# Splitting the first batch's vector-side downsampling pieces between ScalarE and VectorE through two PSUM banks

A Trainium2 kernel in raw Bass, reviewed for correctness before it was run.

## The reference

~~~python
import numpy as np
import jax
import jax.numpy as jnp
def _softmax(x, axis=-1):
    return jax.nn.softmax(x, axis=axis)
def _gelu(x):
    return jax.nn.gelu(x, approximate=True)
def _silu(x):
    return jax.nn.silu(x)
def _sigmoid(x):
    return jax.nn.sigmoid(x)
def _layernorm(x, axis=-1, eps=1e-5):
    m = jnp.mean(x, axis=axis, keepdims=True)
    v = jnp.var(x, axis=axis, keepdims=True)
    return (x - m) / jnp.sqrt(v + eps)
def _scatter_add(tgt, idx, src, axis=0):
    return tgt.at[idx].add(src)
def _segment_sum(src, seg, n):
    return jax.ops.segment_sum(src, seg, n)
kernel_name = 'mk_conv_seq_d1_conv_nchw256_448106'
def setup_inputs(seed: int = 0):
    np.random.seed(seed)
    _w = jnp.asarray
    def _rec_inputs():
        import jax
        import jax.numpy as jnp
        _gk = jax.random.key(seed)
        x = -0.0003929 + 0.9999 * jax.random.normal(jax.random.fold_in(_gk, 1), (4, 256, 128, 128), jnp.float32)
        return x
    x = _rec_inputs()
    def _L0_conv_setup():
        import jax, jax.numpy as jnp
        import numpy as np
        EPS = 1e-05
        def bilinear_resize(x, Ho, Wo):
            B, C, H, W = x.shape
            ys = jnp.linspace(0.0, H - 1.0, Ho)
            xs = jnp.linspace(0.0, W - 1.0, Wo)
            y0 = jnp.floor(ys).astype(jnp.int32)
            x0 = jnp.floor(xs).astype(jnp.int32)
            y1 = jnp.minimum(y0 + 1, H - 1)
            x1 = jnp.minimum(x0 + 1, W - 1)
            wy = (ys - y0).astype(x.dtype)[None, None, :, None]
            wx = (xs - x0).astype(x.dtype)[None, None, None, :]
            rows = x[:, :, y0, :] * (1 - wy) + x[:, :, y1, :] * wy
            return rows[:, :, :, x0] * (1 - wx) + rows[:, :, :, x1] * wx
        def conv1x1(x, w, b=None):
            y = jnp.einsum('bchw,oc->bohw', x, w)
            if b is not None:
                y = y + b[None, :, None, None]
            return y
        def bn(x, scale, bias):
            return x * (scale / jnp.sqrt(1.0 + EPS))[None, :, None, None] + bias[None, :, None, None]
        def att(x, q_w, q_b, k_w, k_b, v_w, v_b, gamma):
            B, C, H, W = x.shape
            N = H * W
            q = conv1x1(x, q_w, q_b).reshape(B, -1, N)
            k = conv1x1(x, k_w, k_b).reshape(B, -1, N)
            v = conv1x1(x, v_w, v_b).reshape(B, C, N)
            energy = jnp.einsum('bdi,bdj->bij', q, k)
            attn = jax.nn.softmax(energy, axis=-1)
            out = jnp.einsum('bcj,bij->bci', v, attn).reshape(B, C, H, W)
            return gamma * out + x
        def forward(x, conv1_w, bn1_s, bn1_b, q_w, q_b, k_w, k_b, v_w, v_b, att_gamma, bn2_s, bn2_b, conv2_w, bn3_s, bn3_b):
            B, C, H, W = x.shape
            shortcut = x
            out = bilinear_resize(x, H // 2, W // 2)
            out = jax.nn.relu(bn(conv1x1(out, conv1_w), bn1_s, bn1_b))
            out = att(out, q_w, q_b, k_w, k_b, v_w, v_b, att_gamma)
            out = jax.nn.relu(bn(out, bn2_s, bn2_b))
            out = bn(conv1x1(out, conv2_w), bn3_s, bn3_b)
            out = bilinear_resize(out, H, W)
            return jax.nn.relu(out + shortcut)
        key = jax.random.key(seed)
        ks = jax.random.split(key, 16)
        B, C, H, W = (4, 256, 128, 128)
        d = C // 8
        s = lambda k, shape, sc=0.05: jax.random.normal(k, shape, dtype=jnp.float32) * sc
        return {'x': jax.random.normal(ks[0], (B, C, H, W), dtype=jnp.float32), 'conv1_w': s(ks[1], (C, C)), 'bn1_s': jnp.ones((C,), jnp.float32), 'bn1_b': jnp.zeros((C,), jnp.float32), 'q_w': s(ks[2], (d, C)), 'q_b': jnp.zeros((d,), jnp.float32), 'k_w': s(ks[3], (d, C)), 'k_b': jnp.zeros((d,), jnp.float32), 'v_w': s(ks[4], (C, C)), 'v_b': jnp.zeros((C,), jnp.float32), 'att_gamma': jnp.float32(0.5), 'bn2_s': jnp.ones((C,), jnp.float32), 'bn2_b': jnp.zeros((C,), jnp.float32), 'conv2_w': s(ks[5], (C, C)), 'bn3_s': jnp.ones((C,), jnp.float32), 'bn3_b': jnp.zeros((C,), jnp.float32)}
    _L0_conv_all = _L0_conv_setup()
    _L0_conv_in = {k: v for k, v in _L0_conv_all.items() if k in ('conv1_w', 'bn1_s', 'bn1_b', 'q_w', 'q_b', 'k_w', 'k_b', 'v_w', 'v_b', 'att_gamma', 'bn2_s', 'bn2_b', 'conv2_w', 'bn3_s', 'bn3_b', )}
    del _L0_conv_all
    return {
        "x": x,
        "L0_conv_conv1_w": _L0_conv_in["conv1_w"],
        "L0_conv_bn1_s": _L0_conv_in["bn1_s"],
        "L0_conv_bn1_b": _L0_conv_in["bn1_b"],
        "L0_conv_q_w": _L0_conv_in["q_w"],
        "L0_conv_q_b": _L0_conv_in["q_b"],
        "L0_conv_k_w": _L0_conv_in["k_w"],
        "L0_conv_k_b": _L0_conv_in["k_b"],
        "L0_conv_v_w": _L0_conv_in["v_w"],
        "L0_conv_v_b": _L0_conv_in["v_b"],
        "L0_conv_att_gamma": _L0_conv_in["att_gamma"],
        "L0_conv_bn2_s": _L0_conv_in["bn2_s"],
        "L0_conv_bn2_b": _L0_conv_in["bn2_b"],
        "L0_conv_conv2_w": _L0_conv_in["conv2_w"],
        "L0_conv_bn3_s": _L0_conv_in["bn3_s"],
        "L0_conv_bn3_b": _L0_conv_in["bn3_b"],
    }
def reference(x, L0_conv_conv1_w, L0_conv_bn1_s, L0_conv_bn1_b, L0_conv_q_w, L0_conv_q_b, L0_conv_k_w, L0_conv_k_b, L0_conv_v_w, L0_conv_v_b, L0_conv_att_gamma, L0_conv_bn2_s, L0_conv_bn2_b, L0_conv_conv2_w, L0_conv_bn3_s, L0_conv_bn3_b):
    import jax
    import jax.numpy as jnp
    def _L0_conv_ref(x, conv1_w, bn1_s, bn1_b, q_w, q_b, k_w, k_b, v_w, v_b, att_gamma, bn2_s, bn2_b, conv2_w, bn3_s, bn3_b):
        import jax, jax.numpy as jnp
        import numpy as np
        EPS = 1e-05
        def bilinear_resize(x, Ho, Wo):
            B, C, H, W = x.shape
            ys = jnp.linspace(0.0, H - 1.0, Ho)
            xs = jnp.linspace(0.0, W - 1.0, Wo)
            y0 = jnp.floor(ys).astype(jnp.int32)
            x0 = jnp.floor(xs).astype(jnp.int32)
            y1 = jnp.minimum(y0 + 1, H - 1)
            x1 = jnp.minimum(x0 + 1, W - 1)
            wy = (ys - y0).astype(x.dtype)[None, None, :, None]
            wx = (xs - x0).astype(x.dtype)[None, None, None, :]
            rows = x[:, :, y0, :] * (1 - wy) + x[:, :, y1, :] * wy
            return rows[:, :, :, x0] * (1 - wx) + rows[:, :, :, x1] * wx
        def conv1x1(x, w, b=None):
            y = jnp.einsum('bchw,oc->bohw', x, w)
            if b is not None:
                y = y + b[None, :, None, None]
            return y
        def bn(x, scale, bias):
            return x * (scale / jnp.sqrt(1.0 + EPS))[None, :, None, None] + bias[None, :, None, None]
        def att(x, q_w, q_b, k_w, k_b, v_w, v_b, gamma):
            B, C, H, W = x.shape
            N = H * W
            q = conv1x1(x, q_w, q_b).reshape(B, -1, N)
            k = conv1x1(x, k_w, k_b).reshape(B, -1, N)
            v = conv1x1(x, v_w, v_b).reshape(B, C, N)
            energy = jnp.einsum('bdi,bdj->bij', q, k)
            attn = jax.nn.softmax(energy, axis=-1)
            out = jnp.einsum('bcj,bij->bci', v, attn).reshape(B, C, H, W)
            return gamma * out + x
        def forward(x, conv1_w, bn1_s, bn1_b, q_w, q_b, k_w, k_b, v_w, v_b, att_gamma, bn2_s, bn2_b, conv2_w, bn3_s, bn3_b):
            B, C, H, W = x.shape
            shortcut = x
            out = bilinear_resize(x, H // 2, W // 2)
            out = jax.nn.relu(bn(conv1x1(out, conv1_w), bn1_s, bn1_b))
            out = att(out, q_w, q_b, k_w, k_b, v_w, v_b, att_gamma)
            out = jax.nn.relu(bn(out, bn2_s, bn2_b))
            out = bn(conv1x1(out, conv2_w), bn3_s, bn3_b)
            out = bilinear_resize(out, H, W)
            return jax.nn.relu(out + shortcut)
        return forward(x, conv1_w, bn1_s, bn1_b, q_w, q_b, k_w, k_b, v_w, v_b, att_gamma, bn2_s, bn2_b, conv2_w, bn3_s, bn3_b)
    def _gn(v, G=32, eps=1e-5):
        B_, C_, H_, W_ = v.shape
        g = v.reshape(B_, G, C_ // G, H_, W_)
        m = jnp.mean(g, axis=(2, 3, 4), keepdims=True)
        s = jnp.var(g, axis=(2, 3, 4), keepdims=True)
        return ((g - m) / jnp.sqrt(s + eps)).reshape(v.shape)
    def _ln_c(v, eps=1e-6):
        m = jnp.mean(v, axis=1, keepdims=True)
        s = jnp.var(v, axis=1, keepdims=True)
        return (v - m) / jnp.sqrt(s + eps)
    def _ln_t(v, eps=1e-5):
        m = jnp.mean(v, axis=-1, keepdims=True)
        s = jnp.var(v, axis=-1, keepdims=True)
        return (v - m) / jnp.sqrt(s + eps)
    def _to_tokens(v):
        B_, C_, H_, W_ = v.shape
        return v.reshape(B_, C_, H_ * W_).transpose(0, 2, 1)
    def _from_tokens(t, like):
        B_, C_, H_, W_ = like.shape
        return t.transpose(0, 2, 1).reshape(B_, C_, H_, W_)
    x = _L0_conv_ref(x, L0_conv_conv1_w, L0_conv_bn1_s, L0_conv_bn1_b, L0_conv_q_w, L0_conv_q_b, L0_conv_k_w, L0_conv_k_b, L0_conv_v_w, L0_conv_v_b, L0_conv_att_gamma, L0_conv_bn2_s, L0_conv_bn2_b, L0_conv_conv2_w, L0_conv_bn3_s, L0_conv_bn3_b)
    return x
_drawn_inputs = setup_inputs
def setup_inputs(seed=0):
    import zlib
    import numpy as np
    out = dict(_drawn_inputs(seed))
    spreads = {'L0_conv_bn1_s': (1.0, 0.2),
     'L0_conv_bn1_b': (0.0, 0.1),
     'L0_conv_q_b': (0.0, 0.8),
     'L0_conv_k_b': (0.0, 0.8),
     'L0_conv_v_b': (0.0, 0.1),
     'L0_conv_bn2_s': (1.0, 0.2),
     'L0_conv_bn2_b': (0.0, 0.1),
     'L0_conv_bn3_s': (1.0, 0.2),
     'L0_conv_bn3_b': (0.0, 0.1)}
    factors = {'L0_conv_q_w': 8.0, 'L0_conv_k_w': 8.0}
    for name, (base, spread) in spreads.items():
        noise = np.random.default_rng([zlib.crc32(name.encode()), seed]).standard_normal(out[name].shape)
        drawn = base * np.exp(spread * noise) if base else spread * noise
        out[name] = jnp.asarray(drawn.astype(out[name].dtype))
    for name, factor in factors.items():
        out[name] = (out[name] * factor).astype(out[name].dtype)
    return out
~~~

## The kernel before

This version passed the check below.

Parts that the change does not touch are left out, as marked.

~~~python
import concourse.bass as bass
from concourse import mybir
from contextlib import ExitStack
F32 = mybir.dt.float32
F32R = mybir.dt.float32r
F16 = mybir.dt.float16
ACT = mybir.ActivationFunctionType
ALU = mybir.AluOpType
AX = mybir.AxisListType
B, C, H, D = 4, 256, 128, 32
S = H // 2
N = S * S
P = 128
CH = C // P
IB = 512
NB = N // IB
IT = IB // P
JT = N // P
JC = N // IB
EU = IT * JC
BR = IB // S
UR = 8
DR = 8
PIECES = 4
VB = 2
VU = JT // VB
LOG_P = 8.0
V_TOP = 2.0 ** 14
BN = 1.0 / (1.0 + 1e-5) ** 0.5
DN, UP = 6, 5
V_OF = (3, 2, 3, 2, 2, 2, 2, 2)
def attention_block_kernel(nc, x, w1, s1, b1, wq, bq, wk, bk, wv, bv, gamma, s2, b2, w2, s3, b3,
                           ident_d, down_w, up_w, out):
    with ExitStack() as ctx:
        def sb(name, shape, dt=F32):
            return ctx.enter_context(nc.sbuf_tensor(name, shape, dt))
        def bank(name):
            return ctx.enter_context(nc.psum_tensor(name, [P, 512], F32))
        def sem(name):
            return ctx.enter_context(nc.semaphore(name))
        xr = sb("xr", [P, NB, CH, BR, S])
        a = sb("a", [P, CH, N])
        ks = sb("ks", [P, N], F32R)
# ... lines 44 to 51 left out
        win = sb("win", [P, 2, CH, BR + 2, S])
        xres = sb("xres", [P, 4, UR, H])
        xin = sb("xin", [P, 2, DR, H])
        rd = sb("rd", [P, UR // 2 + 1, S])
        rt = sb("rt", [P, UR // 2, 2, S])
        y2 = sb("y2", [P, UR, S])
        cd = sb("cd", [P, UR, S + 1])
        ct = sb("ct", [P, UR, S, 2])
        dd = sb("dd", [P, DR // 2, S])
        w1t = sb("w1t", [P, CH, C])
        wvt = sb("wvt", [P, CH, C])
# ... lines 63 to 65 left out
        ident = sb("ident", [P, P])
        dw = sb("dw", [P, S])
        uw = sb("uw", [P, S, 2])
        par = sb("par", [P, 8, CH])
# ... lines 70 to 79 left out
        ones = sb("ones", [1, P])
        vg = sb("vg", [P, 4])
        rl = sb("rl", [P, IT])
        acc = [bank(f"acc{i}") for i in range(IT)]
        et = [bank(f"et{i}") for i in range(2)]
        emx = bank("emx")
        wrk = bank("wrk")
        dw_ld, par_ld, wts_ld = sem("dw_ld"), sem("par_ld"), sem("wts_ld")
        par_ok, wt_rdy, wt_ok, mem_ok, memv_ok = (sem(n) for n in ("par_ok", "wt_rdy", "wt_ok", "mem_ok", "memv_ok"))
        xin_ld = [sem(f"xin_ld{i}") for i in range(2)]
        xres_ld = [sem(f"xres_ld{i}") for i in range(4)]
        stored = [sem(f"stored{i}") for i in range(4)]
        down_p, down_v = sem("down_p"), sem("down_v")
        up_p, up_v = sem("up_p"), sem("up_v")
        up_added, up_relu = sem("up_added"), sem("up_relu")
        c1_rdy, c1_done = sem("c1_rdy"), sem("c1_done")
        qk_rdy, qk_hi, qk_done = sem("qk_rdy"), sem("qk_hi"), sem("qk_done")
        v_rdy, vh_rdy, v_done, vscale = sem("v_rdy"), sem("vh_rdy"), sem("v_done"), sem("vscale")
        amax_part, amax_rdy, bound_row, bound_one, bound_all = (
            sem(n) for n in ("amax_part", "amax_rdy", "bound_row", "bound_one", "bound_all"))
        qm_rdy, emx_rdy, emx_free, m_link, mt_rdy, m_rdy = (
            sem(n) for n in ("qm_rdy", "emx_rdy", "emx_free", "m_link", "mt_rdy", "m_rdy"))
        et_rdy, p_rdy, pl_rdy, pv_done = sem("et_rdy"), sem("p_rdy"), sem("pl_rdy"), sem("pv_done")
        acc_rdy, rl_rdy, acc_out, acc_out_v = sem("acc_rdy"), sem("rl_rdy"), sem("acc_out"), sem("acc_out_v")
        ot_rdy, ot_done, h_rdy = sem("ot_rdy"), sem("ot_done"), sem("h_rdy")
        cv_rdy, y_rdy = sem("cv_rdy"), sem("y_rdy")
        late_v = sem("late_v")
        def at_least(eng, s, value):
            if isinstance(value, int) and value <= 0:
                return
            eng.wait_ge(s, value)
        def walk(eng, enter, block, leave, last_apart=False):
# ... lines 112 to 122 left out
                with eng.Fori(1, B - 1) as b:
                    batch(b)
                batch(B - 1)
            else:
                with eng.Fori(1, B) as b:
                    batch(b)
        def held(eng, value):
            return value if isinstance(value, int) else eng.snap(value)
        def is_first(b):
            return isinstance(b, int) and b == 0
        def is_last(b, c):
            return isinstance(b, int) and b == B - 1 and c == NB - 1
        def up_pieces(b, n, c):
            for j in range(PIECES):
                back = 3 if j < 3 else 2
                g = b * NB + n
                if isinstance(g, int) and g < back:
                    continue
                wrap = c < back
                yield (j, g * PIECES - 11 + j, b - 1 if wrap else b, n + NB - back if wrap else n - back,
                       (c - back) % 2, (1 + j) % PIECES)
            if is_last(b, c):
                for j in range(PIECES, PIECES + MORE_LAST):
                    yield j, (NB * B - 1) * PIECES - 11 + j, b, n - 2, (n - 2) % 2, (1 + j) % PIECES
        def late_piece(u):
            chunk = u // PIECES
            return (u + 3) % 4, B - 1, chunk - (B - 1) * NB, chunk % 2, u % PIECES
        def xslot(j):
            return (j + 1) % 4
        def piece_rows(n, k):
            return k % 2, (n * (2 * BR) + (k // 2) * UR)
        def dram_rows(t, b, half, row, rows):
            v = t[bass.ds(b, 1), half * P:(half + 1) * P, bass.ds(row, rows), :]
            return v.rearrange("o p r c -> (o p) r c")
        def v_before(ck):
            return sum(V_OF[:ck])
        def p_before(ck):
            return PIECES * ck - v_before(ck)
        V_ALL, P_ALL = v_before(NB), p_before(NB)
        XRES_FIRST = [(V_ALL - s + 3) // 4 for s in range(4)]
# ... lines 163 to 168 left out
        def _(sp):
            sp.dma_start(dw[:], down_w.partition_broadcast(P)).then_inc(dw_ld, 16)
            def load_weights():
                sp.dma_start(ident[:], ident_d).then_inc(wts_ld, 16)
                for dst, t in ((osb[:, 0:2, :], w1), (osb[:, 2:4, :], wv), (hbuf[:, :, 0:C], w2)):
                    sp.dma_start(dst, t.rearrange("(o p) c -> p o c", p=P)).then_inc(wts_ld, 16)
                sp.dma_start(hbuf[0:D, 0, C:2 * C], wk).then_inc(wts_ld, 16)
                sp.dma_start(hbuf[0:D, 1, C:2 * C], wq).then_inc(wts_ld, 16)
            def load_parameters():
                n = 0
                for i, t in ((S1, s1), (B1, b1), (S2, s2), (B2, b2), (S3, s3), (B3, b3), (BV, bv)):
                    sp.dma_start(par[:, i, :], t.rearrange("(h p) -> p h", p=P), allow_slow_non_contiguous=True).then_inc(par_ld, 16)
                    n += 1
                for i, t in enumerate((bk, bk, bq, bq)):
                    sp.dma_start(qkb[i * D:(i + 1) * D, :], t.unsqueeze(1)).then_inc(par_ld, 16)
                    n += 1
                sp.dma_start(gam[:], gamma.partition_broadcast(P)).then_inc(par_ld, 16)
                sp.dma_start(uw[:], up_w.partition_broadcast(P)).then_inc(par_ld, 16)
                assert n + 2 == N_PAR
            for d in (*FIRST_LOADS, *(d for d in range(NB * PIECES) if d not in FIRST_LOADS)):
                ck, j = divmod(d, PIECES)
                if d == FIRST_LOADS[-1]:
                    load_weights()
                    load_parameters()
                src = dram_rows(x, 0, j % 2, (2 * ck + j // 2) * DR, DR)
                if j < V_OF[ck]:
                    i = v_before(ck) + j
                    at_least(sp, down_v, DN * (i - 3))
                    sp.dma_start(xres[:, i % 4], src).then_inc(xres_ld[i % 4], 16)
                else:
                    i = p_before(ck) + j - V_OF[ck]
                    at_least(sp, down_p, DN * (i - 1))
                    sp.dma_start(xin[:, i % 2], src).then_inc(xin_ld[i % 2], 16)
            def load_shortcut(j, u, b, n, k):
                half, row = piece_rows(n, k)
                s = xslot(j)
                uses = (u - s) // 4 if isinstance(u, int) else None
                at_least(sp, stored[s], (u - s) * 4 if uses is None else uses * 16)
                if isinstance(u, int) and u < 4:
                    sp.wait_ge(down_v, DN * V_ALL)
                sp.dma_start(xres[:, s], dram_rows(x, b, half, row, UR)).then_inc(xres_ld[s], 16)
            def enter(b):
                pass
            def blk(b, n, c):
                ups = {j: (u, ub, un, k) for j, u, ub, un, _, k in up_pieces(b, n, c)}
                for j in range(PIECES):
                    if not (isinstance(b, int) and b == B - 1):
                        i = n * PIECES + j
                        sp.wait_ge(down_p, down_count(b + 1, i - 1))
                        sp.dma_start(xin[:, j % 2], dram_rows(x, b + 1, j % 2, (n * 2 + j // 2) * DR, DR)).then_inc(
                            xin_ld[j % 2], 16)
                    if j in ups:
# ... lines 221 to 223 left out
            def leave(b):
                pass
            walk(sp, enter, blk, leave, last_apart=True)
            for u in range(LATE, PIECES * NB * B):
                j, ub, un, _, k = late_piece(u)
                load_shortcut(j, u, ub, un, k)
            for s in range(4):
                sp.wait_ge(stored[s], 16 * B * NB)
        def down_piece(eng, ops, s, count, src, tmp, dst, first_small_row):
            pair = src.rearrange("p (r two) c -> p r two c", two=2)
            even, odd = pair[:, :, 0, :], pair[:, :, 1, :]
            rw = dw[:, bass.ds(first_small_row, DR // 2)].unsqueeze(2).broadcast_to([P, DR // 2, H])
            cw = dw[:, :].unsqueeze(1).broadcast_to([P, DR // 2, S])
            cols = even.rearrange("p r (c two) -> p r c two", two=2)
            ops.tensor_tensor(odd, odd, even, ALU.subtract).then_inc(s, 1)
            eng.wait_ge(s, count + 1)
            ops.tensor_tensor(odd, odd, rw, ALU.mult).then_inc(s, 1)
            eng.wait_ge(s, count + 2)
            ops.tensor_tensor(even, even, odd, ALU.add).then_inc(s, 1)
            eng.wait_ge(s, count + 3)
            ops.tensor_tensor(tmp, cols[:, :, :, 1], cols[:, :, :, 0], ALU.subtract).then_inc(s, 1)
            eng.wait_ge(s, count + 4)
            ops.tensor_tensor(tmp, tmp, cw, ALU.mult).then_inc(s, 1)
            eng.wait_ge(s, count + 5)
            ops.tensor_tensor(dst, cols[:, :, :, 0], tmp, ALU.add).then_inc(s, 1)
        def up_chain(eng, ops, s, base, n, par_, k, buffers, added):
            rd_, rt_, y2_, cd_, ct_ = buffers
            half, q = k % 2, k // 2
            w = win[:, par_, half, q * (BR // 2):q * (BR // 2) + BR // 2 + 2, :]
            R = UR // 2
            ops.tensor_tensor(rd_, w[:, 1:R + 2, :], w[:, 0:R + 1, :], ALU.subtract).then_inc(s, 1)
            eng.wait_ge(s, base + 1)
            first = n * BR + q * R
# ... lines 257 to 262 left out
            mid = w[:, 1:R + 1, :].unsqueeze(2).broadcast_to([P, R, 2, S])
            ops.tensor_tensor(y2_.rearrange("p (r two) c -> p r two c", two=2), mid, rt_, ALU.add).then_inc(s, 1)
            eng.wait_ge(s, base + 3)
            ops.tensor_tensor(cd_[:, :, 1:S], y2_[:, :, 1:S], y2_[:, :, 0:S - 1], ALU.subtract).then_inc(s, 1)
            eng.wait_ge(s, base + 4)
            at_least(eng, up_added, added * 2)
# ... lines 269 to 323 left out
        def _(act):
            ops = nc.scalar
            def weights_of(s, t):
                act.wait_ge(et_rdy, s + 1)
                at_least(act, pv_done, s - 3)
                ops.activation(ph[:, t % 4, :], et[t % 2][:, :], ACT.Exp)
                ops.activation(et[t % 2][:, :], et[t % 2][:, :], ACT.Exp).then_inc(p_rdy, 1)
            def relu_h(chunk, half):
                act.wait_ge(ot_done, chunk * 2 + (half + 1))
                ops.activation(hbuf[:, half, :], hbuf[:, half, :], ACT.Relu, bias=par[:, B2, half:half + 1],
                               scale=par[:, S2, half:half + 1]).then_inc(h_rdy, 1)
            def bn3(chunk, par_, half, first, last):
                act.wait_ge(cv_rdy, chunk * 2 + (half + 1))
                if half == 0:
                    at_least(act, up_p, (chunk - 1) * (UP * PIECES))
                    at_least(act, y_rdy, chunk * 2)
                new, old = win[:, par_, half], win[:, 1 - par_, half]
                cv = wrk[:, :].rearrange("p (r c) -> p r c", c=S)
                jobs = [(new[:, 0:1, :], cv[:, 0:1, :])] if first else [(old[:, BR + 1:BR + 2, :], cv[:, 0:1, :])]
                if last:
                    jobs.append((new[:, BR + 1:BR + 2, :], cv[:, BR - 1:BR, :]))
                if not first:
                    ops.copy(new[:, 0, :], old[:, BR, :])
                for dst, src in jobs + [(new[:, 1:BR + 1, :], cv)]:
                    done = ops.activation(dst, src, ACT.Identity, bias=par[:, B3, half:half + 1], scale=par[:, S3, half:half + 1])
                done.then_inc(y_rdy, 1)
            def final_relu(j, i):
                act.wait_ge(up_added, i * 2 + 2)
                ops.activation(xres[:, xslot(j)], xres[:, xslot(j)], ACT.Relu).then_inc(up_relu, 1)
            def store(j, i, b, n, k):
                half, row = piece_rows(n, k)
                act.wait_ge(up_relu, i + 1)
                act.dma_start(dram_rows(out, b, half, row, UR), xres[:, xslot(j)]).then_inc(stored[xslot(j)], 16)
            act.wait_ge(par_ok, PAR_OPS)
            def conv1_out(b, ck, oh):
                u = 2 * ck + oh
                act.wait_ge(c1_rdy, b * (2 * NB) + (u + 1))
                ops.activation(a[:, oh, ck * IB:(ck + 1) * IB], acc[bank_of("conv1", u)][:, :], ACT.Relu,
                               bias=par[:, B1, oh:oh + 1], scale=par[:, S1, oh:oh + 1]).then_inc(c1_done, 1)
            def qk_high(b, ck):
                cs = slice(ck * IB, (ck + 1) * IB)
                act.wait_ge(qk_rdy, b * NB + (ck + 1))
                ps = acc[bank_of("qk", ck)]
                ops.activation(ks[0:2 * D, cs], ps[0:2 * D, :], ACT.Identity, bias=qkb[0:2 * D, :])
                ops.activation(qs[0:2 * D, cs], ps[2 * D:4 * D, :], ACT.Identity, bias=qkb[2 * D:4 * D, :])
                ops.activation(qs[2 * D:3 * D, cs], ps[2 * D:3 * D, :], ACT.Identity,
                               bias=qkb[2 * D:3 * D, :]).then_inc(qk_hi, 1)
            def values_high(b, v):
                if v == 0:
                    act.wait_ge(vscale, b * 4 + 4)
                act.wait_ge(v_rdy, b * VU + (v + 1))
                ops.activation(vh[:, v * VB:(v + 1) * VB, 0:C], acc[bank_of("values", v)][:, :].rearrange("p (j c) -> p j c", c=C),
                               ACT.Copy, scale=vg[:, 2:3]).then_inc(vh_rdy, 1)
            def enter(b):
                for kind, i in A_SEQUENCE:
                    if kind == "conv1":
                        conv1_out(b, i // 2, i % 2)
                        if i == 1 and not is_first(b):
                            for half in range(2):
                                relu_h(b * NB - 1, half)
                    elif kind == "qk":
                        qk_high(b, i)
                    elif kind == "values":
                        values_high(b, i)
                    elif kind == "energies":
                        weights_of(b * (NB * JT) + i, i)
            def blk(b, n, c):
                g = held(act, b * NB + n)
                s0 = held(act, g * JT)
                ups = {j: (u, ub, un, k) for j, u, ub, un, _, k in up_pieces(b, n, c)}
                before = {}
                if not (isinstance(g, int) and g < 3):
                    before = {j: (u, ub, un, k) for j, u, ub, un, _, k in
                              (up_pieces(b, n - 1, c - 1) if c else up_pieces(b - 1, NB - 1, NB - 1))}
                t_cv, t_relu = (T_CV_LAST, T_RELU_LAST) if is_last(b, c) else (T_CV, T_RELU if c < NB - 1 else T_RELU_7)
                for t in range(JT):
                    if c > 0 and t in (T_OT[0] + 2, T_OT[1] + 2):
                        relu_h(g - 1, T_OT.index(t - 2))
                    if t in (t_cv[0] + 1, t_cv[1] + 1) and not (isinstance(g, int) and g == 0):
                        bn3(g - 1, (c - 1) % 2, t_cv.index(t - 1), c == 1, c == 0)
                    if t in t_relu and t_relu.index(t) in ups:
                        final_relu(t_relu.index(t), ups[t_relu.index(t)][0])
                    if t - 1 in t_relu and t_relu.index(t - 1) in ups:
                        store(t_relu.index(t - 1), *ups[t_relu.index(t - 1)])
                    if t == T_RELU_BEFORE and 3 in before:
                        final_relu(3, before[3][0])
                    if t == T_RELU_BEFORE + 1 and 3 in before:
                        store(3, *before[3])
                    if t == JT - 1:
                        for it in range(IT - 1):
                            act.wait_ge(rl_rdy, g * IT + (it + 1))
                            ops.activation(osb[:, it, :], acc[it][:, 0:C], ACT.Copy, scale=rl[:, it:it + 1]).then_inc(acc_out, 1)
                    if t + AHEAD < JT or c < NB - 1:
                        weights_of(s0 + (t + AHEAD), (t + AHEAD) % JT)
# ... lines 418 to 433 left out
        def _(dve):
            ops = nc.vector
            ops.memset(qs[3 * D:P, :].bitcast(F32), 0.0).then_inc(memv_ok, 1)
            def transposed_weights():
                for i, dst in enumerate((w1t, wvt, w2t)):
                    dve.wait_ge(wt_rdy, i + 1)
                    ops.tensor_copy(dst[:].rearrange("p h c -> p (h c)"), acc[i][:, :])
                dve.wait_ge(wt_rdy, 4)
                for i in range(4):
                    last = ops.tensor_copy(wqk[:, :, i * D:(i + 1) * D],
                                           acc[3][:, 0:4 * D].rearrange("p (w h d) -> p w h d", w=2, h=CH)[:, i // 2])
                last.then_inc(wt_ok, 1)
                dve.wait_ge(wt_ok, 1)
                ops.scalar_tensor_tensor(wva[:], wvt[:], -1.0, wvt[:], ALU.mult, ALU.max).then_inc(wt_ok, 1)
            def first_down(ck):
                for j in range(V_OF[ck]):
                    i = v_before(ck) + j
                    dve.wait_ge(xres_ld[i % 4], 16 * (i // 4 + 1))
                    small = (2 * ck + j // 2) * (DR // 2)
                    down_piece(dve, ops, down_v, DN * i, xres[:, i % 4], rt[:, :, 0, :],
                               xr[:, ck, j % 2, (j // 2) * (DR // 2):(j // 2 + 1) * (DR // 2), :], small)
            dve.wait_ge(dw_ld, 16)
            first_down(0)
            transposed_weights()
            dve.wait_ge(par_ld, 16 * N_PAR)
            for i in (S1, S2, S3):
                ops.tensor_scalar(par[:, i, :], par[:, i, :], BN, None, ALU.mult)
            ops.tensor_scalar(par[:, BV, :], par[:, BV, :], gam[:, 0:1], None, ALU.mult).then_inc(par_ok, 1)
            dve.wait_ge(par_ok, 1)
            ops.tensor_tensor(par[:, BV, :], par[:, BV, :], par[:, S2, :], ALU.mult).then_inc(par_ok, 1)
            dve.wait_ge(par_ok, 2)
            ops.tensor_tensor(par[:, B2, :], par[:, B2, :], par[:, BV, :], ALU.add).then_inc(par_ok, 1)
            first_down(1)
            def row_max(g, u, bank):
                dve.wait_ge(emx_rdy, g * EU + (u + 1))
                ops.reduce_max(mx[:, u % IT, u // IT:u // IT + 1], bank[:, :], AX.X).then_inc(emx_free, 1)
            def next_max(g, units):
                u = units.pop(0)
                row_max(g, u, (emx, wrk)[MAX_BANK[u]])
            def shift(g):
                dve.wait_ge(emx_free, g * EU + EU)
                ops.reduce_max(m4[:], mx[:], AX.X).then_inc(m_link, 1)
                dve.wait_ge(m_link, g * 4 + 1)
                ops.tensor_scalar(mn[:], m4[:], -1.0, LOG_P, ALU.mult, ALU.add).then_inc(m_link, 1)
                dve.wait_ge(m_link, g * 4 + 2)
                ops.tensor_copy(mhl[:, :, 0], mn[:]).then_inc(m_link, 1)
                dve.wait_ge(m_link, g * 4 + 3)
                ops.tensor_tensor(mhl[:, :, 1], mn[:], mhl[:, :, 0].bitcast(F32), ALU.subtract).then_inc(m_link, 1)
            def shift_rows(g, n):
                dve.wait_ge(mt_rdy, g + 1)
                ops.tensor_copy(qs[3 * D:3 * D + 2, bass.ds(n * IB, IB)], wrk[0:2, :]).then_inc(m_rdy, 1)
            def low_parts(s, t):
                dve.wait_ge(p_rdy, s + 1)
                at_least(dve, pv_done, s - 3)
                ops.tensor_tensor(pl[:, t % 4, :], et[t % 2][:, :], ph[:, t % 4, :], ALU.subtract).then_inc(pl_rdy, 1)
            def copy_queries(n):
                ops.tensor_copy(qm[:, :], qs[0:3 * D, bass.ds(n * IB, IB)].bitcast(F32)).then_inc(qm_rdy, 1)
            def residual(chunk, n, half):
                dve.wait_ge(ot_rdy, chunk * 2 + (half + 1))
                at_least(dve, cv_rdy, chunk * 2)
                ops.scalar_tensor_tensor(hbuf[:, half, :], wrk[:, :], vg[:, 3:4], a[:, half, bass.ds(n * IB, IB)], ALU.mult,
                                         ALU.add).then_inc(ot_done, 1)
            def add_piece(j, u, part):
                if part == 0:
                    dve.wait_ge(up_p, u * UP + UP)
                add_part(j, u, part, u, y2, ct)
            def add_part(j, u, part, i, y2, ct):
                rs = slice((part % 2) * (UR // 2), (part % 2 + 1) * (UR // 2))
                xs = xres[:, xslot(j), rs, :]
                if part == 0:
                    dve.wait_ge(xres_ld[xslot(j)], (u - xslot(j)) * 4 + 16 * (XRES_FIRST[xslot(j)] + 1))
                if part < 2:
                    xs4 = xs.rearrange("p r (c two) -> p r c two", two=2)
                    ops.tensor_tensor(xs4, xs4, y2[:, rs].unsqueeze(3).broadcast_to([P, UR // 2, S, 2]), ALU.add).then_inc(up_v, 1)
                else:
                    dve.wait_ge(up_v, i * 2 + (part - 1))
                    ops.tensor_tensor(xs, xs, ct[:, rs].rearrange("p r c two -> p r (c two)"), ALU.add).then_inc(up_added, 1)
            def qk_low(b, ck):
                cs = slice(ck * IB, (ck + 1) * IB)
# ... lines 513 to 515 left out
                for t, r in ((ks, slice(D, 2 * D)), (qs, slice(2 * D, 3 * D))):
                    last = ops.scalar_tensor_tensor(t[r, cs], ps[r, :], qkb[r, :], t[r, cs].bitcast(F32), ALU.add, ALU.subtract)
                last.then_inc(qk_done, 1)
                if ck == 0:
# ... lines 520 to 524 left out
            def values_low(b, v):
                dve.wait_ge(vh_rdy, b * VU + (v + 1))
                js = slice(v * VB, (v + 1) * VB)
                ops.scalar_tensor_tensor(vl[:, js, :], acc[bank_of("values", v)][:, :].rearrange("p (j c) -> p j c", c=C),
                                         vg[:, 2:3], vh[:, js, 0:C], ALU.mult, ALU.subtract).then_inc(v_done, 1)
            def enter(b):
                for kind, i in V_SEQUENCE:
                    if kind == "conv1":
                        if i % 2 == 0 and is_first(b) and i // 2 + 2 < NB:
                            first_down(i // 2 + 2)
                    elif kind == "qk":
                        if i < NB - 1:
                            largest_a(b, i)
                        qk_low(b, i)
                    elif kind == "max":
                        row_max(b * NB, i, (emx, *et)[i % 3])
                        if i == EU - 1:
                            shift(b * NB)
                    elif kind == "bound_row":
                        largest_a(b, NB - 1)
                        dve.wait_ge(amax_part, b * NB + NB)
                        ops.reduce_max(am1[:], am[:].rearrange("p k h -> p h k"), AX.X).then_inc(amax_rdy, 1)
                    elif kind == "bound_all":
                        dve.wait_ge(bound_row, b + 1)
                        ops.reduce_max(vb[:], wrk[0:1, 0:C], AX.X).then_inc(bound_one, 1)
                    elif kind == "scale":
                        dve.wait_ge(bound_all, b + 1)
                        ops.tensor_scalar(vg[:, 0:1], wrk[:, C:C + 1], 1e-30, None, ALU.max).then_inc(vscale, 1)
                        dve.wait_ge(vscale, b * 4 + 1)
                        ops.reciprocal(vg[:, 1:2], vg[:, 0:1]).then_inc(vscale, 1)
                        ops.tensor_scalar(vg[:, 3:4], vg[:, 0:1], gam[:, 0:1], 1.0 / V_TOP, ALU.mult, ALU.mult).then_inc(vscale, 1)
                        dve.wait_ge(vscale, b * 4 + 2)
                        ops.tensor_scalar(vg[:, 2:3], vg[:, 1:2], V_TOP, None, ALU.mult).then_inc(vscale, 1)
                        dve.wait_ge(vscale, b * 4 + 4)
                    elif kind == "values":
                        values_low(b, i)
                    elif kind == "shift_rows":
                        shift_rows(b * NB, 0)
                    elif kind == "energies" and i < 2:
                        low_parts(b * (NB * JT) + i, i)
            def row_sum(g, it):
# ... lines 566 to 570 left out
            def blk(b, n, c):
# ... lines 572 to 577 left out
                for t in range(JT):
# ... lines 579 to 585 left out
                    if t == JT - 1:
# ... lines 587 to 589 left out
                        ops.tensor_scalar(osb[:, IT - 1, :], acc[IT - 1][:, 0:C], rl[:, IT - 1:IT], None,
                                          ALU.mult).then_inc(acc_out_v, 1)
                    if t + 2 < JT or more:
                        low_parts(s0 + (t + 2), (t + 2) % JT)
# ... lines 594 to 615 left out
            for i, u in enumerate(LATE_ORDER):
                j, _, un, pr, k = late_piece(u)
                if u in LATE_POOL:
                    dve.wait_ge(up_p, (LATE + LATE_POOL.index(u) + 1) * UP)
                    y2_c, ct_c = y2, ct
                else:
# ... lines 622 to 630 left out
        def _(pe):
# ... lines 632 to 646 left out
            pe.wait_ge(memv_ok, 1)
            def max_unit(g, u, bank, before):
                jc, it = divmod(u, IT)
                if u == 0:
# ... lines 651 to 654 left out
            def shift_transposes(g):
                pe.wait_ge(m_link, g * 4 + 4)
                for it in range(IT):
                    last = nc.tensor.transpose(wrk[0:2, it * P:(it + 1) * P], mhl[:, it, :].bitcast(F32), ident[:, :])
                last.then_inc(mt_rdy, 1)
            def energies(s, t, n):
                at_least(pe, pl_rdy, s - 1)
                mm(et[t % 2][:, :], ks[0:3 * D + 2, t * P:(t + 1) * P], qs[0:3 * D + 2, bass.ds(n * IB, IB)], start=True,
                   stop=True).then_inc(et_rdy, 1)
            def out_transposes(g, half):
                pe.wait_ge(acc_out, g * (IT - 1))
                pe.wait_ge(acc_out_v, g)
                if not half:
                    at_least(pe, y_rdy, g * 2 - 2)
                if half:
                    pe.wait_ge(ot_done, g * 2 - 1)
                for it in range(IT):
                    last = nc.tensor.transpose(wrk[:, it * P:(it + 1) * P], osb[:, it, half * P:(half + 1) * P], ident[:, :])
                last.then_inc(ot_rdy, 1)
            def conv2(chunk, half):
                pe.wait_ge(h_rdy, chunk * 2 + 2)
                if half:
                    pe.wait_ge(y_rdy, chunk * 2 + 1)
                for h in range(CH):
                    last = mm(wrk[:, :], w2t[:, h, half * P:(half + 1) * P], hbuf[:, h, :], start=h == 0, stop=h == CH - 1)
                last.then_inc(cv_rdy, 1)
            def conv1(b, ck, oh):
                if oh == 0:
                    if is_first(b):
                        pe.wait_ge(down_v, DN * v_before(ck + 1))
                        pe.wait_ge(down_p, DN * p_before(ck + 1))
                    else:
                        pe.wait_ge(down_p, down_count(b, PIECES * (ck + 1)))
                for h in range(CH):
                    last = mm(acc[bank_of("conv1", 2 * ck + oh)][:, :], w1t[:, h, oh * P:(oh + 1) * P], xr[:, ck, h].rearrange("p r c -> p (r c)"),
                              start=h == 0, stop=h == CH - 1)
                last.then_inc(c1_rdy, 1)
            def qk(b, ck):
                pe.wait_ge(c1_done, b * (2 * NB) + (2 * ck + 2))
                for h in range(CH):
                    last = mm(acc[bank_of("qk", ck)][:, :], wqk[:, h, :], a[:, h, ck * IB:(ck + 1) * IB], start=h == 0,
                              stop=h == CH - 1)
# ... lines 697 to 704 left out
            def bank_read(b, kind, i):
                p = RING.index((kind, i))
                if p < IT - 1:
                    at_least(pe, acc_out, 0 if is_first(b) else b * (NB * (IT - 1)) + (p + 2 - IT))
                    return
                if p < IT:
                    at_least(pe, acc_out_v, b * NB)
                    return
                kind, i = RING[p - 4]
                done, per_batch = {"conv1": (c1_done, 2 * NB), "qk": (qk_done, NB), "values": (v_done, VU)}[kind]
                pe.wait_ge(done, b * per_batch + (i + 1))
            def enter(b):
                for kind, i in SEQUENCE:
                    if kind == "max":
                        if i % IT == 0:
                            pe.wait_ge(qk_done, b * NB + (i // IT + 1))
                        max_unit(b * NB, i, (emx, *et)[i % 3], i - 2)
                    elif kind == "bound_row":
                        pe.wait_ge(amax_rdy, b + 1)
                        at_least(pe, ot_done, b * (2 * NB))
                        for h in range(CH):
                            last = mm(wrk[0:1, 0:C], am1[:, h:h + 1], wva[:, h, :], start=h == 0, stop=h == CH - 1)
                        last.then_inc(bound_row, 1)
                    elif kind == "bound_all":
                        pe.wait_ge(bound_one, b + 1)
                        mm(wrk[:, C:C + 1], ones[0:1, :], vb[0:1, 0:1], start=True, stop=True).then_inc(bound_all, 1)
                    elif kind == "shift":
                        pe.wait_ge(vscale, b * 4 + 1)
                        shift_transposes(b * NB)
# ... lines 734 to 737 left out
                    elif kind in ("conv1", "qk", "values"):
                        bank_read(b, kind, i)
                        if kind == "conv1":
                            conv1(b, i // 2, i % 2)
                            if i < 2 and not is_first(b):
                                out_transposes(b * NB, i)
                        elif kind == "qk":
# ... lines 745 to 809 left out
FIRST_LOADS = (0, 3, 1, 2, 6, 4)
N_PAR = 13
PAR_OPS = 3
# ... lines 813 to 831 left out
SEQUENCE, V_SEQUENCE = _sequence(False), _sequence(True)
A_SEQUENCE = [x for x in SEQUENCE if x != ("values", 0)]
A_SEQUENCE.insert(A_SEQUENCE.index(("qk", NB - 1)) + 1, ("values", 0))
RING = [x for x in SEQUENCE if x[0] in ("conv1", "qk", "values")]
# ... lines 836 to 838 left out
AHEAD = 3
T_OT = (1, 5)
T_CV = (20, 22)
T_WRK = (8, T_CV[0])
EMAX_AT, MAX_BANK, MAX_BEFORE = [], [], []
# ... lines 844 to 856 left out
FIRST_IN_WRK = _wrk_units[0]
LAST_BEFORE_CONV2 = max(_u for _u in _wrk_units if _u < EMAX_AT[T_CV[0]][0])
FIRST_AFTER_CONV2 = min(_u for _u in _wrk_units if _u > EMAX_AT[T_CV[1]][0])
T_SHIFT = 26
T_MT = 27
T_ADD = ((4, 5, 6, 8), (12, 13, 14, 16), (18, 20, 21, 22), (28, 28, 29, 29))
T_RELU = (9, 17, 24)
T_ADD_7 = ((4, 5, 6, 8), (14, 15, 16, 17), (22, 23, 24, 25), (29, 30, 31, 31))
T_RELU_7 = (9, 19, 27)
T_RELU_BEFORE = 1
MORE_LAST = 2
T_CV_LAST = (12, 14)
T_ADD_LAST = ((1, 3, 4, 5), (7, 8, 9, 10), (11, 12, 13, 14), (20, 21, 22, 23), (25, 26, 27, 28), (30, 30, 31, 31))
T_RELU_LAST = (6, 11, 16, 24, 29)
LATE = PIECES * (NB * B - 1) - 11 + PIECES + MORE_LAST
LATE_ORDER = tuple(LATE + i for i in (0, 2, 1, 4, 3, 6, 5, 8, 7))
LATE_POOL = tuple(LATE + i for i in (0, 1, 3, 5, 7))
LATE_POOL_LAST_CHUNK = PIECES * (NB * B - 1) - 2
assert sorted(LATE_ORDER) == list(range(LATE, PIECES * NB * B)) and LATE_POOL_LAST_CHUNK in LATE_POOL
_INS = ['x', 'L0_conv_conv1_w', 'L0_conv_bn1_s', 'L0_conv_bn1_b', 'L0_conv_q_w', 'L0_conv_q_b', 'L0_conv_k_w',
        'L0_conv_k_b', 'L0_conv_v_w', 'L0_conv_v_b', 'L0_conv_att_gamma', 'L0_conv_bn2_s', 'L0_conv_bn2_b',
        'L0_conv_conv2_w', 'L0_conv_bn3_s', 'L0_conv_bn3_b']
def kernel(**inputs):
# ... lines 880 to 884 left out
    def put(name, a):
        arrays[name] = a
        args.append(nc.dram_tensor(name, a.shape, mybir.dt.from_np(a.dtype), kind="ExternalInput").ap())
# ... lines 888 to 894 left out
    out = nc.dram_tensor("out", (B, C, H, H), F32, kind="ExternalOutput").ap()
# ... lines 896 to 899 left out
~~~

## The change

For the pieces of the first batch's 2x downsample that VectorE used to do alone, ScalarE now applies the row weights. It writes the even rows times 1-w into a PSUM bank (`wrk` or `et[1]`, alternating by piece) and scales the odd rows by w in place in `xres`. VectorE then needs five tensor ops per piece instead of six, and some of the early work moves to ScalarE, which is otherwise idle there. `et[1]` is taken out of the rotation for the first batch's maxima, so those use `emx` and `et[0]` with a correspondingly tighter wait.

~~~diff
--- before.py
+++ after.py
@@ -26,9 +26,9 @@
 VU = JT // VB
 LOG_P = 8.0
 V_TOP = 2.0 ** 14
 BN = 1.0 / (1.0 + 1e-5) ** 0.5
-DN, UP = 6, 5
+DN, DV, UP = 6, 5, 5
 V_OF = (3, 2, 3, 2, 2, 2, 2, 2)
 def attention_block_kernel(nc, x, w1, s1, b1, wq, bq, wk, bk, wv, bv, gamma, s2, b2, w2, s3, b3,
                            ident_d, down_w, up_w, out):
     with ExitStack() as ctx:
@@ -88,9 +88,9 @@
         par_ok, wt_rdy, wt_ok, mem_ok, memv_ok = (sem(n) for n in ("par_ok", "wt_rdy", "wt_ok", "mem_ok", "memv_ok"))
         xin_ld = [sem(f"xin_ld{i}") for i in range(2)]
         xres_ld = [sem(f"xres_ld{i}") for i in range(4)]
         stored = [sem(f"stored{i}") for i in range(4)]
-        down_p, down_v = sem("down_p"), sem("down_v")
+        down_p, down_v, rows_w = sem("down_p"), sem("down_v"), sem("rows_w")
         up_p, up_v = sem("up_p"), sem("up_v")
         up_added, up_relu = sem("up_added"), sem("up_relu")
         c1_rdy, c1_done = sem("c1_rdy"), sem("c1_done")
         qk_rdy, qk_hi, qk_done = sem("qk_rdy"), sem("qk_hi"), sem("qk_done")
@@ -131,8 +131,12 @@
         def is_first(b):
             return isinstance(b, int) and b == 0
         def is_last(b, c):
             return isinstance(b, int) and b == B - 1 and c == NB - 1
+        def first_maxima(b, i):
+            return ((emx, et[0])[i % 2], i - 1) if is_first(b) else ((emx, *et)[i % 3], i - 2)
+        def weighted(i):
+            return (wrk, et[1])[i % 2][:, :].rearrange("p (r c) -> p r c", c=H)
         def up_pieces(b, n, c):
             for j in range(PIECES):
                 back = 3 if j < 3 else 2
                 g = b * NB + n
@@ -192,9 +196,9 @@
                     load_parameters()
                 src = dram_rows(x, 0, j % 2, (2 * ck + j // 2) * DR, DR)
                 if j < V_OF[ck]:
                     i = v_before(ck) + j
-                    at_least(sp, down_v, DN * (i - 3))
+                    at_least(sp, down_v, DV * (i - 3))
                     sp.dma_start(xres[:, i % 4], src).then_inc(xres_ld[i % 4], 16)
                 else:
                     i = p_before(ck) + j - V_OF[ck]
                     at_least(sp, down_p, DN * (i - 1))
@@ -204,9 +208,9 @@
                 s = xslot(j)
                 uses = (u - s) // 4 if isinstance(u, int) else None
                 at_least(sp, stored[s], (u - s) * 4 if uses is None else uses * 16)
                 if isinstance(u, int) and u < 4:
-                    sp.wait_ge(down_v, DN * V_ALL)
+                    sp.wait_ge(down_v, DV * V_ALL)
                 sp.dma_start(xres[:, s], dram_rows(x, b, half, row, UR)).then_inc(xres_ld[s], 16)
             def enter(b):
                 pass
             def blk(b, n, c):
@@ -353,8 +357,22 @@
             def store(j, i, b, n, k):
                 half, row = piece_rows(n, k)
                 act.wait_ge(up_relu, i + 1)
                 act.dma_start(dram_rows(out, b, half, row, UR), xres[:, xslot(j)]).then_inc(stored[xslot(j)], 16)
+            def weight_rows(ck, js):
+                for j in js:
+                    i = v_before(ck) + j
+                    x8 = xres[:, i % 4]
+                    ev = weighted(i)
+                    act.wait_ge(xres_ld[i % 4], 16 * (i // 4 + 1))
+                    at_least(act, down_v, DV * (i - 1))
+                    for r in range(DR // 2):
+                        w = ((2 * ck + j // 2) * (DR // 2) + r) / (S - 1)
+                        ops.activation(ev[:, r, :], x8[:, 2 * r, :], ACT.Copy, scale=1.0 - w)
+                        last = ops.activation(x8[:, 2 * r + 1, :], x8[:, 2 * r + 1, :], ACT.Copy, scale=w)
+                    last.then_inc(rows_w, 1)
+            for ck in range(2):
+                weight_rows(ck, range(V_OF[ck]))
             act.wait_ge(par_ok, PAR_OPS)
             def conv1_out(b, ck, oh):
                 u = 2 * ck + oh
                 act.wait_ge(c1_rdy, b * (2 * NB) + (u + 1))
@@ -376,8 +394,10 @@
                                ACT.Copy, scale=vg[:, 2:3]).then_inc(vh_rdy, 1)
             def enter(b):
                 for kind, i in A_SEQUENCE:
                     if kind == "conv1":
+                        if is_first(b) and i // 2 + 2 < NB:
+                            weight_rows(i // 2 + 2, range(V_OF[i // 2 + 2])[i % 2::2])
                         conv1_out(b, i // 2, i % 2)
                         if i == 1 and not is_first(b):
                             for half in range(2):
                                 relu_h(b * NB - 1, half)
@@ -447,12 +467,22 @@
                 ops.scalar_tensor_tensor(wva[:], wvt[:], -1.0, wvt[:], ALU.mult, ALU.max).then_inc(wt_ok, 1)
             def first_down(ck):
                 for j in range(V_OF[ck]):
                     i = v_before(ck) + j
-                    dve.wait_ge(xres_ld[i % 4], 16 * (i // 4 + 1))
-                    small = (2 * ck + j // 2) * (DR // 2)
-                    down_piece(dve, ops, down_v, DN * i, xres[:, i % 4], rt[:, :, 0, :],
-                               xr[:, ck, j % 2, (j // 2) * (DR // 2):(j // 2 + 1) * (DR // 2), :], small)
+                    odd = xres[:, i % 4].rearrange("p (r two) (c k) -> p r two c k", two=2, k=2)[:, :, 1]
+                    ev = weighted(i).rearrange("p r (c k) -> p r c k", k=2)
+                    right, step = rd[:, 0:DR // 2, :], rt[:, :, 0, :]
+                    cw = dw[:, :].unsqueeze(1).broadcast_to([P, DR // 2, S])
+                    dst = xr[:, ck, j % 2, (j // 2) * (DR // 2):(j // 2 + 1) * (DR // 2), :]
+                    dve.wait_ge(rows_w, i + 1)
+                    ops.tensor_tensor(ev[:, :, :, 0], odd[:, :, :, 0], ev[:, :, :, 0], ALU.add).then_inc(down_v, 1)
+                    ops.tensor_tensor(right, odd[:, :, :, 1], ev[:, :, :, 1], ALU.add).then_inc(down_v, 1)
+                    dve.wait_ge(down_v, DV * i + 2)
+                    ops.tensor_tensor(ev[:, :, :, 1], right, ev[:, :, :, 0], ALU.subtract).then_inc(down_v, 1)
+                    dve.wait_ge(down_v, DV * i + 3)
+                    ops.tensor_tensor(step, ev[:, :, :, 1], cw, ALU.mult).then_inc(down_v, 1)
+                    dve.wait_ge(down_v, DV * i + 4)
+                    ops.tensor_tensor(dst, step, ev[:, :, :, 0], ALU.add).then_inc(down_v, 1)
             dve.wait_ge(dw_ld, 16)
             first_down(0)
             transposed_weights()
             dve.wait_ge(par_ld, 16 * N_PAR)
@@ -536,9 +566,9 @@
                         if i < NB - 1:
                             largest_a(b, i)
                         qk_low(b, i)
                     elif kind == "max":
-                        row_max(b * NB, i, (emx, *et)[i % 3])
+                        row_max(b * NB, i, first_maxima(b, i)[0])
                         if i == EU - 1:
                             shift(b * NB)
                     elif kind == "bound_row":
                         largest_a(b, NB - 1)
@@ -680,9 +710,9 @@
                 last.then_inc(cv_rdy, 1)
             def conv1(b, ck, oh):
                 if oh == 0:
                     if is_first(b):
-                        pe.wait_ge(down_v, DN * v_before(ck + 1))
+                        pe.wait_ge(down_v, DV * v_before(ck + 1))
                         pe.wait_ge(down_p, DN * p_before(ck + 1))
                     else:
                         pe.wait_ge(down_p, down_count(b, PIECES * (ck + 1)))
                 for h in range(CH):
@@ -717,9 +747,9 @@
                 for kind, i in SEQUENCE:
                     if kind == "max":
                         if i % IT == 0:
                             pe.wait_ge(qk_done, b * NB + (i // IT + 1))
-                        max_unit(b * NB, i, (emx, *et)[i % 3], i - 2)
+                        max_unit(b * NB, i, *first_maxima(b, i))
                     elif kind == "bound_row":
                         pe.wait_ge(amax_rdy, b + 1)
                         at_least(pe, ot_done, b * (2 * NB))
                         for h in range(CH):
~~~

## The check

The check is the build for the chip, then a run in the instruction-level simulator with its race detector on. The run must end, and the outputs must be finite and agree with the reference within bounds. The ways it can end:

A. it passes
B. a data race: two accesses to the same memory (SBUF, PSUM or DRAM) that nothing orders, a PSUM bank conflict among them
C. a semaphore race: a wait that different increments can meet, or an increment or clear that is not ordered with a wait and can change what the wait sees
D. deadlock or hang: instructions wait on each other for ever, whether the build finds the cycle, the simulator stops, or the run times out
E. NaN or inf turns up in an output or on the way
F. wrong values: finite, but they differ from the reference by more than the check allows
G. a read of memory that was never written or still holds another tile's data, or an access out of bounds
H. the build refuses the kernel: no space, an operand or instruction that the hardware rules do not allow, or a check of the builder such as low-precision accumulation
I. the chip stops the program with an error

## The review, before the run

**Order of the `rows_w` increments (most doubtful).** VectorE takes pieces in ascending `i`, each behind `dve.wait_ge(rows_w, i + 1)`. This is right only if ScalarE finishes pieces in the same order.
- Chunks 0 and 1 go through `weight_rows(ck, range(V_OF[ck]))`, which gives i = 0,1,2 and then 3,4 in order.
- Later chunks go through `range(V_OF[i // 2 + 2])[i % 2::2]`. A chunk of two pieces gives [0] and then [1], which is in order.
- `V_OF[2]` is 3. At conv1 item 0 the slice is `range(3)[0::2]` = 0, 2, and at item 1 it is 1. With `v_before(2)` = 5, ScalarE therefore handles pieces 5, 7, 6.

Tracing chunk 2:
- Piece 5 raises `rows_w` to 6, and VectorE does piece 5, so `down_v` reaches 30.
- ScalarE's piece 7 waits for `xres_ld[3]` >= 32 and `down_v` >= 30. Both are met. It fills `et[1]`, scales `xres[:, 3]` and raises `rows_w` to 7.
- VectorE's piece 6 waits for `rows_w` >= 7 and starts, although piece 6 has not been weighted. It reads raw odd rows in `xres[:, 2]`, and reads and writes `wrk`, which holds piece 4's remains.
- VectorE no longer waits on `xres_ld`. For piece 7 ScalarE has waited only on slot 3's load.
- After `conv1_out(0, 0, 0)`, ScalarE does piece 6. Its waits are `xres_ld[2]` >= 32 and `down_v` >= 25, which cover pieces 0 to 4 only. It writes `wrk` and `xres[:, 2]` with no order against VectorE's piece 6 ops on the same bytes. The Trainium skill's PSUM page says two engines on one bank and quadrant must be kept apart.

Nothing blocks here. Piece 7 on VectorE waits for 8, which arrives. The accesses are unordered, and the values of piece 6 would also be wrong. All increments of `rows_w` come from ScalarE in program order, so the seventh is always the same one. The semaphore is deterministic but stands for the wrong piece.

**Bank reuse, pieces in order.** `at_least(act, down_v, DV * (i - 1))` means piece i-2 is complete, which matches the two alternating banks. Safe outside chunk 2.

**`xres` reuse.** SP waits for `DV * (i - 3)`, which is piece i-4 done. ScalarE's accesses to a slot precede VectorE's through `rows_w` when the order holds. The `DV * V_ALL` wait before the first shortcut loads is consistent.

**VectorE chain.** There are five increments per piece, with waits at +2, +3 and +4. `rd` is rewritten only after the previous piece's subtract has finished, and `rt` only after the previous final add. Each op has at most one PSUM input. Safe.

**`rd` and `rt` against the upsample.** The upsample needs `win`, which follows conv2 and so PE's wait for all of `down_v`. The Pool code is only partly shown, but the dependency chain covers it.

**Maxima banks.** With two banks, unit i needs unit i-2 read, which is a count of i-1. `first_maxima` returns exactly that, and PE and VectorE both use it. The later uses of `wrk` and `et[1]` follow PE's wait for `down_v` at conv1 of chunk 7.

**Start-up deadlock.** ScalarE's pieces 3 and 4 need `down_v` of 10 and 15, which `first_down(0)` alone supplies. `par_ok` is raised before `first_down(1)`. SP's order of loads supplies each piece. No cycle found.

**Shapes and numerics.** The bank views are [P, 4, 128], and the `(c k)` split gives 64 pairs. Row weights are row/63, reaching 1 at row 63, which matches the reference's last row. All data is fp32.

**Least trust:** the strided slice passed to `weight_rows` in ScalarE's `enter`, for the three-piece chunk 2.

A 2%, B 91%, C 2%, D 1%, E 0.5%, F 2%, G 0.5%, H 1%, I 0%
Forecast: B

## The result

The version failed with a data race.

~~~text
RaceCondition: Single-core race (core 0)
READ(xres) without proper synchronization with prior op WRITE(xres) which is Activation instruction #59, but this READ is only synchronized with Activation instructions through #56.
Prior Instruction I-9301 : ACT Activation out=[dt.float32@xres_set+2176:[[4096, 128], [1, 128]]] in=[dt.float32@xres_set+2176:[[4096, 128], [1, 128]], 0, 0.25396825396825395, 0] func=ActivationFunctionType.Copy 
Current Instruction I-20409 : DVE TensorTensor wait:S[rows_w]>=7 out=[dt.float32@wrk_set:[[512, 128], [2, 256]]] in=[dt.float32@xres_set+2176:[[4096, 128], [256, 4], [2, 64]], dt.float32@wrk_set:[[512, 128], [2, 256]]] op=AluOpType.add  update:S[down_v]++1
~~~

## The repair

A later version passed the same check. Against the failing version:

~~~diff
--- before.py
+++ after.py
@@ -390,19 +390,20 @@
                 if v == 0:
                     act.wait_ge(vscale, b * 4 + 4)
                 act.wait_ge(v_rdy, b * VU + (v + 1))
                 ops.activation(vh[:, v * VB:(v + 1) * VB, 0:C], acc[bank_of("values", v)][:, :].rearrange("p (j c) -> p j c", c=C),
                                ACT.Copy, scale=vg[:, 2:3]).then_inc(vh_rdy, 1)
             def enter(b):
                 for kind, i in A_SEQUENCE:
                     if kind == "conv1":
                         if is_first(b) and i // 2 + 2 < NB:
-                            weight_rows(i // 2 + 2, range(V_OF[i // 2 + 2])[i % 2::2])
+                            js = range(V_OF[i // 2 + 2])
+                            weight_rows(i // 2 + 2, js[2:] if i % 2 else js[:2])
                         conv1_out(b, i // 2, i % 2)
                         if i == 1 and not is_first(b):
                             for half in range(2):
                                 relu_h(b * NB - 1, half)
                     elif kind == "qk":
                         qk_high(b, i)
                     elif kind == "values":
                         values_high(b, i)
                     elif kind == "energies":
~~~

## Why

**The fault.** VectorE's `first_down` takes pieces in ascending `i` and starts each one behind `dve.wait_ge(rows_w, i + 1)`. That wait counts finished pieces. It means "piece i is weighted" only if ScalarE also finishes pieces in ascending order. The line that breaks this is `weight_rows(i // 2 + 2, range(V_OF[i // 2 + 2])[i % 2::2])`.

`V_OF` is `(3, 2, 3, 2, 2, 2, 2, 2)`. Chunks 0 and 1 are weighted through the full range, in order. Of the later chunks only chunk 2 has three pieces, and `v_before(2)` is 3 + 2 = 5. At conv1 item 0 the slice `[0::2]` gives j = 0, 2, and at item 1 `[1::2]` gives j = 1. ScalarE therefore weights pieces 5, 7, 6, while VectorE consumes 5, 6, 7.

**How the message follows.** Each piece costs ScalarE eight activations, two for each of four row pairs.
- Pieces 0 to 4 are #1 to #40, piece 5 is #41 to #48 and piece 7 is #49 to #56.
- #56 is the last activation of piece 7, and it raises `rows_w` to 7.
- `conv1_out` for item 0 is #57. Piece 6 then begins: #58 writes the even row into `wrk`, and #59 scales the odd row in `xres`.

The operands agree with this count. An `xres` slot holds 8 × 128 = 1024 elements per partition, so offset 2176 is slot 2, row 1. Slot 2 is 6 % 4. The scale 0.25396825… is 16/63, which is `(2 * ck + j // 2) * (DR // 2) + r` with ck = 2, j = 1, r = 0, divided by `S - 1`.

The reading instruction carries `wait:S[rows_w]>=7`, which is i + 1 for piece 6. Its first input is the even columns of the four odd rows in slot 2. The increment that takes `rows_w` to 7 comes from #56, so the wait covers ScalarE "through #56" and does not cover #59.

The other waits do not help. VectorE no longer waits on `xres_ld`. ScalarE's piece 6 waits for its own load on `xres_ld[2]` and for `down_v` of 25, which is pieces 0 to 4; neither orders it against VectorE's piece 6.

**The repair.** The cure is `js[2:] if i % 2 else js[:2]`. Chunk 2 now gives pieces 5 and 6 at item 0 and piece 7 at item 1. `rows_w` then reaches 7 only after the last activation of piece 6. The same wait now covers the `xres` rows, the `wrk` rows and, through ScalarE's `xres_ld` wait, the load. This removes the fault and does not merely quiet the detector.

For two-piece chunks the line moves the second piece from the odd conv1 item to the even one. Those chunks were already in order, so that effect is scheduling only. The `js = range(...)` line only names the range.

**Not settled.** The message names `xres`. The even rows of piece 6 in `wrk` stand in the same unordered position by the code, but no run reported them. The message lists the ScalarE write as the prior op, which does not say which access would come first in other timings. Whether the values would have failed the comparison was not run.

## On a chip

Yes by the code: with `rows_w` at 7 from piece 7, VectorE may read slot 2's rows before ScalarE has scaled them. The Trainium skill's PSUM page says that two engines in one bank and quadrant at the same time raise a collision error and can read wrong data or lose writes, and VectorE and ScalarE are both free to be in `wrk` for piece 6. No chip run was made.

## The review in hindsight

The review was right, and the deciding step was to expand the strided slice with the real `V_OF`: "At conv1 item 0 the slice is `range(3)[0::2]` = 0, 2, and at item 1 it is 1." It then compared the resulting order 5, 7, 6 with VectorE's ascending `rows_w` waits. It also separated the letters correctly: `rows_w` has one incrementing engine in program order, so the semaphore is deterministic and the data is what races.

The review's words that piece 6 "has not been weighted" state what the wait permits. The tool lists ScalarE's write as the prior op, so the message shows the missing order and not that VectorE must come first. The review's added claim that the values of piece 6 would also be wrong was not settled by the run. The race does not depend on it.

## What to carry to other kernels

When a counting semaphore stands for "item i is ready", list the order in which the producer finishes items and the order in which the consumer takes them, and compare the two. A stride or slice that spreads items over loop trips must be expanded for every item count in the table, since `[i % 2::2]` keeps order for two items and breaks it for three. If a consumer's own load wait is dropped because the producer waits on its behalf, a wrong order can also lose the ordering against the load.
